# Multi-head attention followed by top-2 mixture-of-experts feed-forward with shared expert

A Trainium2 kernel in raw Bass, and a series of changes to it. Each change is traced through the code, then its result is given.

The kernel handles 2048 rows in 16 groups of 128. It normalizes each group, stacks bf16 high and low parts for the score matmuls, takes row maxima, exponentials and weighted values, and adds the result to the input rows. A shared feed-forward pass runs over every 256 rows, and afterwards each of eight experts gathers its slots, computes its layer and adds its scaled output to `out` with an accumulating indirect DMA. Python lists hold one instruction queue per engine, and generators interleave the stages while the lists are filled. Every ordering between engines is a semaphore mark that a producer's `done=` advances and a consumer's `wait` names. `bank_free` keeps the last such mark for each of the eight PSUM banks, and the SBUF region of the attention stage is later overlaid by the expert buffers.

## The inputs

The reference program's inputs, by name, type and shape:

~~~text
x: float32 [8, 256, 512]
ctx_2048: float32 [8, 256, 512]
itok_B_779_1933: int32 [8]
L0_ffn_gate_w: float32 [512, 8]
L0_ffn_w1: float32 [8, 512, 2048]
L0_ffn_b1: float32 [8, 2048]
L0_ffn_w2: float32 [8, 2048, 512]
L0_ffn_b2: float32 [8, 512]
L0_ffn_wd: float32 [8, 512, 32]
L0_ffn_wu: float32 [8, 32, 512]
L0_ffn_sw1: float32 [512, 2048]
L0_ffn_sb1: float32 [2048]
L0_ffn_sw2: float32 [2048, 512]
L0_ffn_sb2: float32 [512]
L0_ffn_swd: float32 [512, 32]
L0_ffn_swu: float32 [32, 512]
~~~

## The kernel

This version passes the check below. Parts that the changes do not touch are left out, as marked.

~~~python
from contextlib import ExitStack
import concourse.bass as bass
from concourse import mybir
import numpy as np
F32 = mybir.dt.float32
BF16 = mybir.dt.bfloat16
I32 = mybir.dt.int32
ALU = mybir.AluOpType
ACT = mybir.ActivationFunctionType
X_AXIS = mybir.AxisListType.X
P = 128
B, C, L = 8, 256, 512
T, D = B * C, L
HEADS, HD = 8, 32
GROUPS = T // P
GH = P // HD
QT = L // P
SCALE = 1.0 / (64 ** 0.5 * float(np.log(20)))
EPS = 1e-5
E, TOPK, RANK = 8, 2, 32
F = 4 * D
CAP = int(T * 1.25 / E)
SLOTS = TOPK * CAP
CH = SLOTS // P
KB, FB = D // P, F // P
PASS = 256
GPP = PASS // P
DROPPED = 1 << 14
WIDE = RANK * 3
class Signal:
    def __init__(self, sem, step):
        self.sem, self.step, self.value = sem, step, 0
    def now(self):
        return self, self.value
class Queue:
    def __init__(self):
        self.items, self.passed = [], {}
    def wait(self, *marks):
        for signal, value in marks:
            if self.passed.get(signal, 0) < value:
                self.passed[signal] = value
                self.items.append((None, signal.sem, value, None))
    def do(self, instruction, *args, done=None, **kwargs):
        self.items.append((instruction, args, kwargs, done))
        if done is not None:
            done.value += done.step
            return done.now()
    def issue(self, engine):
        for instruction, a, b, done in self.items:
            if instruction is None:
                engine.wait_ge(a, b)
            else:
                issued = instruction(*a, **b)
                if done is not None:
                    issued.then_inc(done.sem, done.step)
def build(nc, x, ctx_in, itok, gate_w, w1, b1, w2, b2, wd, wu, sw1, sb1, sw2, sb2, swd, swu, out):
    stack = ExitStack()
    with stack:
        def sb(name, shape, dt):
            return stack.enter_context(nc.sbuf_tensor(name, shape, dt))
        def signal(name, step=1):
            return Signal(stack.enter_context(nc.semaphore(name)), step)
        def dma_signal(name):
            return signal(name, 16)
# ... lines 65 to 69 left out
        xn_rows = nc.dram_tensor("normed_rows", [T + P, 2 * D], BF16, kind="Internal").ap()
        table = nc.dram_tensor("slot_table", [E * SLOTS, 2], I32, kind="Internal").ap()
# ... lines 72 to 91 left out
        gate = sb("gate", [P, KB, E], F32)
        logits = sb("logits", [P, GROUPS, E], F32)
        slots = sb("slots", [P, E, CH, 2], I32)
        base = nc.sbuf_base
        offset = [base + (-base) % 64]
        region_start = offset[0]
        limit = nc.sbuf_usable_end
        def at(name, shape, dt, size):
            n = size
            for s in shape[1:]:
                n *= s
            t = nc.alloc_sbuf_tensor_at(name, shape, dt, offset=offset[0])
            offset[0] += n + (-n) % 64
            if offset[0] > limit:
                raise ValueError(f"{name} ends at {offset[0]}, {limit} is the limit")
            return t
        xth = [at(f"xth{i}", [P, KB, PASS], BF16, 2) for i in range(2)]
        xtl = [at(f"xtl{i}", [P, KB, PASS], BF16, 2) for i in range(2)]
        NX, NS = 4, 4
        xin = [at(f"xin{i}", [P, L], F32, 4) for i in range(NX)]
        cin = [at(f"cin{i}", [P, L], F32, 4) for i in range(2)]
        xn = at("xn", [P, L], F32, 4)
        routing_start = offset[0]
        QS = [at(f"QS{i}", [P, GH, L], BF16, 2) for i in range(NS)]
        KS = [at(f"KS{i}", [P, GH, L], BF16, 2) for i in range(NS)]
        VT = [at(f"VT{i}", [P, 2, QT, P], BF16, 2) for i in range(2)]
        prob = [at(f"prob{i}", [P, L], F32, 4) for i in range(3)]
        shh, shl = (hidden[:, k * FB * PASS:(k + 1) * FB * PASS].rearrange("p (f n) -> p f n", n=PASS) for k in range(2))
        NPH = 8
        spare = hidden[:, 2 * FB * PASS:2 * FB * PASS + 2 * NPH * L].rearrange("p (n l) -> p n l", l=L)
        ph = [spare[:, i, :] for i in range(NPH)]
        pl = [spare[:, NPH + i, :] for i in range(NPH)]
        split = [hidden[:, 2 * FB * PASS + (2 * NPH + 4 * i) * L:][:, 0:4 * L].rearrange("p (n l) -> p n l", l=L) for i in range(2)]
        rowmax = [at(f"rowmax{i}", [P, GH * QT], F32, 4) for i in range(2)]
        MS = at("MS", [P, GH * QT, HD], BF16, 2)
        rden = at("rden", [P, L], F32, 4)
        x2s = [at(f"x2_{i}", [P, L], F32, 4) for i in range(2)]
        x2r = [at(f"x2r{i}", [P, 2, L], BF16, 2) for i in range(2)]
        x2t = at("x2t", [P, KB, P], F32, 4)
        stat = at("stat", [P, 2, 6], F32, 4)
        mv = at("mv", [P, 2, 4], F32, 4)
        scale_i = at("scale_i", [P, B], I32, 4)
        scale_f = at("scale_f", [P, B], F32, 4)
        scales = at("scales", [P, B], F32, 4)
        offset[0] = region_start
        NST = 3
        stage = [at(f"stage{i}", [P, 2048], F32, 4) for i in range(NST)]
        xg = at("xg", [P, CH, 2 * D], BF16, 2)
        eth = [at(f"eth{i}", [P, KB, SLOTS], BF16, 2) for i in range(2)]
        etl = [at(f"etl{i}", [P, KB, SLOTS], BF16, 2) for i in range(2)]
        PB = stack.enter_context(nc.psum_tensor("banks", [P, 8, 512], F32))
        def bank(i):
            return PB[:, i, :]
        s_const = signal("s_const")
        s_pool = signal("s_pool")
        s_dve = signal("s_dve")
        s_act = signal("s_act")
        s_small = dma_signal("s_small")
        def fill(view, value):
            pool.do(gp.memset, view, value, done=s_pool)
            pool.wait(s_pool.now())
        small = []
        small.append(sp.do(nc.sync.dma_start, scale_i[:, :], itok.rearrange("(a b) -> a b", a=1).partition_broadcast(P).rearrange("p a b -> p (a b)"), done=s_small))
        small.append(sp.do(nc.sync.dma_start, gate[:, :, :], gate_w.rearrange("(k p) e -> p k e", p=P), done=s_small))
        small.append(sp.do(nc.sync.dma_start, b1rows[:, :], b1.rearrange("e (c p) -> (e c) p", p=P), done=s_small))
        small.append(sp.do(nc.sync.dma_start, sb1rows[:, :], sb1.rearrange("(c p) -> c p", p=P), done=s_small))
        small.append(sp.do(nc.sync.dma_start, b2f[0:E, :], b2, done=s_small))
        small.append(sp.do(nc.sync.dma_start, b2f[E:E + 1, :], sb2.rearrange("(a d) -> a d", a=1), done=s_small))
        loaded_small = small[-1]
        fill(ident[:, :], 0.0)
        pool.do(gp.affine_select, out=ident[:, :], in_=ident[:, :], compare_op=ALU.not_equal, fill=1.0,
                base=0, pattern=[[-1, P]], channel_multiplier=1, done=s_pool)
        pool.wait(s_pool.now())
# ... lines 165 to 178 left out
        for queue in (dve, pe, act):
            queue.wait(s_const.now(), constants)
        s_scale = signal("s_scale")
        dve.wait(loaded_small)
# ... lines 183 to 188 left out
        def step(*args, **kwargs):
            mark = dve.do(*args, done=s_dve, **kwargs)
            dve.wait(mark)
            return mark
        def chain():
            last = []
            def link(*args, done=s_dve, **kwargs):
                dve.wait(*last)
                last[:] = [dve.do(*args, done=done, **kwargs)]
                return last[0]
            return link
# ... lines 200 to 209 left out
        dve.do(dv.tensor_copy, b1cols[:, :], bank(3)[:, 0:P], done=s_biasc)
        m_biascols = dve.do(dv.tensor_copy, sb1cols[:, :], bank(3)[:, P:P + FB], done=s_biasc)
        act.wait(m_biascols)
        s_x = [dma_signal(f"s_x{i}") for i in range(NX)]
        s_c = [dma_signal(f"s_c{i}") for i in range(2)]
        s_rstd = signal("s_rstd")
        s_split = signal("s_split")
        s_khi = signal("s_khi")
        s_stack = [dma_signal(f"s_stack{i}") for i in range(NS)]
        s_vt, s_vtc = signal("s_vt"), signal("s_vtc")
        s_phv = signal("s_phv")
        s_S, s_max = signal("s_S"), signal("s_max")
        s_ms, s_mrow, s_mrowc = signal("s_ms"), signal("s_mrow"), signal("s_mrowc")
        s_ST, s_exp, s_ph, s_pl, s_pv = (signal(n) for n in ("s_ST", "s_exp", "s_ph", "s_pl", "s_pv"))
        s_out = signal("s_out")
        s_x1st = [dma_signal(f"s_x1st{i}") for i in range(GROUPS)]
        s_x2, s_x2r = signal("s_x2hi"), signal("s_x2lo")
        s_x2st = [dma_signal(f"s_x2st{i}") for i in range(2)]
        s_x2t, s_x2tc = signal("s_x2t"), signal("s_x2tc")
        s_gate, s_logit, s_xt = signal("s_gate"), signal("s_logit"), signal("s_xt")
        x_loaded, c_loaded, split_done, khi_done, stacked, vt_done = {}, {}, {}, {}, {}, {}
        s_released, st_done, mrow_done, out_done, x1_stored, x2_stored = {}, {}, {}, {}, {}, {}
        xt_ready = {}
        bank_free = {i: m_biascols for i in range(8)}
        def layer_norm(src, dst, k, link):
            link(dv.bn_stats, stat[:, k, :], src)
            yield
            link(dv.bn_aggr, mv[:, k, 0:2], stat[:, k, :])
            yield
            m = link(dv.tensor_scalar, mv[:, k, 2:3], mv[:, k, 1:2], EPS, None, ALU.add)
            pool.wait(m)
            m = pool.do(gp.tensor_tensor, mv[:, k, 3:4], mv[:, k, 2:3], half[:, :], ALU.pow, done=s_rstd)
            yield
            yield
            dve.wait(m)
            link(dv.tensor_scalar, dst, src, mv[:, k, 0:1], mv[:, k, 3:4], ALU.subtract, ALU.mult)
            yield
        def load_group(g):
            rows = slice(P * g, P * g + P)
            if g >= NX:
                sp.wait(x2_done[g - NX], x1_stored[g - NX])
            x_loaded[g] = sp.do(nc.sync.dma_start, xin[g % NX][:, :], x_rows[rows, :], done=s_x[g % NX])
            if g >= 2:
                sp.wait(split_done[g - 2], khi_done[g - 2])
            c_loaded[g] = sp.do(nc.sync.dma_start, cin[g % 2][:, :], ctx_rows[rows, :], done=s_c[g % 2])
        def prepare(g):
# ... lines 256 to 263 left out
            if g:
                dve.wait(split_done[g - 1])
            yield from layer_norm(xin[g % NX][:, :], xn[:, :], 0, link)
            link(dv.tensor_copy, part[:, 0, :], xn[:, :])
            act.wait(c_loaded[g])
            khi_done[g] = act.do(ac.activation, part[:, 2, :], cin[g % 2][:, :], ACT.Copy, done=s_khi)
            yield
            link(dv.tensor_tensor, part[:, 1, :], xn[:, :], part[:, 0, :], ALU.subtract, done=s_split)
            yield
            dve.wait(khi_done[g], c_loaded[g])
            split_done[g] = dve.do(dv.tensor_tensor, part[:, 3, :], cin[g % 2][:, :], part[:, 2, :],
                                   ALU.subtract, done=s_split)
            yield
            if g >= NS:
                sp.wait(st_done[g - NS])
            sp.wait(split_done[g], khi_done[g])
            for dst, parts in ((QS[s], (0, 1, 0)), (KS[s], (2, 2, 3))):
                for k, which in enumerate(parts):
                    for h in range(GH):
                        rows = slice(HD * h, HD * h + HD)
                        sp.do(nc.sync.dma_start, dst[HD * k:HD * k + HD, h, :], part[rows, which, :], done=s_stack[s])
            stacked[g] = s_stack[s].now()
            yield
        def transpose_values(g, b):
            pe.wait(split_done[g], khi_done[g], bank_free[b])
            view = bank(b).bitcast(BF16)
            for k in range(2):
                for t in range(QT):
                    at_ = (k * QT + t) * P
                    pe.do(tr, view[:, at_:at_ + P], split[g % 2][:, 2 + k, t * P:t * P + P], identb[:, :],
                          done=s_vt if (k, t) == (1, QT - 1) else None)
            vt_done[g] = s_vt.now()
            act.wait(vt_done[g])
            if g >= 2:
                act.wait(pv_done[g - 2])
            bank_free[b] = act.do(ac.activation, VT[g % 2][:, :, :, :].rearrange("p a t c -> p (a t c)"), view[:, :],
                                  ACT.Copy, done=s_vtc)
            vtc_done[g] = bank_free[b]
        pv_done, vtc_done = {}, {}
        def score_max(g, i, b):
            h, t = divmod(i, QT)
            s = g % NS
            pe.wait(stacked[g], bank_free[b])
            m = pe.do(mm, bank(b), QS[s][0:96, h, t * P:t * P + P], KS[s][0:96, h, :], start=True, stop=True, done=s_S)
            dve.wait(m)
            bank_free[b] = dve.do(dv.reduce_max, rowmax[g % 2][:, i:i + 1], bank(b), X_AXIS, done=s_max)
        def max_rows(g, b):
# ... lines 311 to 316 left out
            m = dve.do(dv.scalar_tensor_tensor, MS[:, :, 1], mx, -1.0, MS[:, :, 0], ALU.mult, ALU.subtract, done=s_ms)
            pe.wait(m, bank_free[b])
            for t in range(QT):
                for h in range(GH):
# ... lines 321 to 324 left out
            act.wait(mrow_done[g])
            for h in range(GH):
                act.do(ac.activation, QS[s][96:P, h, :], bank(b)[HD * h:HD * h + HD, :], ACT.Copy, done=s_mrowc)
            bank_free[b] = s_mrowc.now()
            mrowc_done[g] = bank_free[b]
        mrowc_done = {}
        tick = {"st": 0}
        ph_mark, pl_mark, ph_read = {}, {}, {}
        def exponentials(g, i, b):
            t, h = divmod(i, GH)
            s, n = g % NS, tick["st"]
            tick["st"] += 1
            pe.wait(stacked[g], mrowc_done[g], bank_free[b])
            m = pe.do(mm, bank(b), KS[s][:, h, t * P:t * P + P], QS[s][:, h, :], start=True, stop=True, done=s_ST)
            act.wait(m)
            if n >= 3:
                act.wait(ph_mark[n - 3], pl_mark[n - 3])
            m = act.do(ac.activation, prob[n % 3][:, :], bank(b), ACT.Exp, scale=scales[:, g // 2:g // 2 + 1], done=s_exp)
            bank_free[b] = m
            if n >= NPH:
                (dve if n % 2 else act).wait(ph_read[n - NPH])
                pool.wait(ph_read[n - NPH])
            if n % 2:
                dve.wait(m)
                ph_mark[n] = dve.do(dv.tensor_copy, ph[n % NPH], prob[n % 3][:, :], done=s_phv)
            else:
                act.wait(m)
                ph_mark[n] = act.do(ac.activation, ph[n % NPH], prob[n % 3][:, :], ACT.Copy, done=s_ph)
            pool.wait(ph_mark[n], m)
            pl_mark[n] = pool.do(gp.tensor_tensor, pl[n % NPH], prob[n % 3][:, :], ph[n % NPH],
                                 ALU.subtract, done=s_pl)
            if i == GH * QT - 1:
                st_done[g] = s_ST.now()
        def weighted_values(g, t, b_out, b_sum):
            n0 = g * GH * QT + t * GH
            v = VT[g % 2]
            pe.wait(vtc_done[g], ph_mark[n0 + GH - 2], ph_mark[n0 + GH - 1], pl_mark[n0 + GH - 1])
            if t == 0:
                pe.wait(bank_free[b_out], bank_free[b_sum])
            work = [(b_sum, None, ph), (b_out, 0, ph), (b_out, 1, ph), (b_sum, None, pl), (b_out, 0, pl)]
            opened = set()
            for k, (b, part, src) in enumerate(work):
                for h in range(GH):
                    cols = slice(HD * h, HD * h + HD)
                    lhsT = ones[:, 0:HD] if part is None else v[:, part, t, cols]
                    last = (k, h) == (len(work) - 1, GH - 1)
                    pe.do(mm, bank(b)[cols, :], lhsT, src[(n0 + h) % NPH],
                          start=t == 0 and b not in opened, stop=t == QT - 1 and k >= 3, done=s_pv if last else None)
                opened.add(b)
            for h in range(GH):
                ph_read[n0 + h] = s_pv.now()
            if t == QT - 1:
                pv_done[g] = s_pv.now()
        def finish_attention(g, b_out, b_sum):
            rows = slice(P * g, P * g + P)
            link = chain()
            dve.wait(pv_done[g])
            if g:
                dve.wait(out_done[g - 1])
            for q in range(QT):
                cols = slice(q * P, q * P + P)
                link(dv.reciprocal, rden[:, cols], bank(b_sum)[:, cols])
                yield
            bank_free[b_sum] = s_dve.now()
            o = xin[g % NX]
            bank_free[b_out] = link(dv.tensor_tensor, rden[:, :], bank(b_out), rden[:, :], ALU.mult)
            yield
            out_done[g] = link(dv.tensor_tensor, o[:, :], o[:, :], rden[:, :], ALU.add, done=s_out)
            sp.wait(out_done[g])
            x1_stored[g] = sp.do(nc.sync.dma_start, out[rows, :], o[:, :], done=s_x1st[g])
            yield
            x2 = x2s[g % 2]
            if g >= 2:
                dve.wait(x2t_done[g - 2])
            yield from layer_norm(o[:, :], x2[:, :], 1, link)
            x2_done[g] = s_dve.now()
            if g >= 2:
                dve.wait(x2_stored[g - 2])
            r = x2r[g % 2]
            link(dv.tensor_copy, r[:, 0, :], x2[:, :])
            yield
            m = link(dv.tensor_tensor, r[:, 1, :], x2[:, :], r[:, 0, :], ALU.subtract, done=s_x2r)
            sp.wait(m)
            x2_stored[g] = sp.do(nc.sync.dma_start, xn_rows[rows, :], r[:, :, :].rearrange("p a d -> p (a d)"), done=s_x2st[g % 2])
            yield
        x2t_done, x2_done = {}, {}
        def transpose_tokens(g, b):
            p, col = g // GPP, (g % GPP) * P
            x2 = x2s[g % 2]
            pe.wait(x2_done[g], bank_free[b])
            for k in range(KB):
                pe.do(tr, bank(b)[:, k * P:k * P + P], x2[:, k * P:k * P + P], ident[:, :], done=s_x2t if k == KB - 1 else None)
            x2t_done[g] = s_x2t.now()
            act.wait(x2t_done[g])
            if g:
                act.wait(xt_ready[g - 1], gate_done[g - 1])
            m = act.do(ac.activation, x2t[:, :, :].rearrange("p k t -> p (k t)"), bank(b), ACT.Copy, done=s_x2tc)
            pe.wait(m)
            for k in range(KB):
                pe.do(mm, bank(b)[:, 0:E], x2t[:, k, :], gate[:, k, :], start=k == 0, stop=k == KB - 1,
                      done=s_gate if k == KB - 1 else None)
            gate_done[g] = s_gate.now()
            hi, lo = xth[p % 2][:, :, col:col + P], xtl[p % 2][:, :, col:col + P]
# ... lines 428 to 430 left out
            step(dv.tensor_copy, hi, x2t[:, :, :])
            xt_ready[g] = dve.do(dv.tensor_tensor, lo, x2t[:, :, :], hi, ALU.subtract, done=s_xt)
            dve.wait(gate_done[g])
            bank_free[b] = dve.do(dv.tensor_copy, logits[:, g, :], bank(b)[:, 0:E], done=s_logit)
        gate_done, pass_up_done = {}, {}
        s_up, s_gelu, s_hh, s_hl = signal("s_up"), signal("s_gelu"), signal("s_hh"), signal("s_hl")
        s_hha, s_hlp = signal("s_hha"), signal("s_hlp")
        s_down, s_y = signal("s_down"), signal("s_y")
        s_yst = [dma_signal(f"s_yst{i}") for i in range(3)]
        count = {"up": 0, "down": 0, "rank": 0}
        gelu_mark, h_split, low_done, y_stored = {}, {}, {}, {}
        low_read = {}
        last_down = [constants]
        w1_ready, w2_ready, wd_ready, wu_ready = {}, {}, {}, {}
        def rank_features(x_hi, x_lo, halves, units):
            n = count["rank"]
            count["rank"] += 1
            b0 = units[count["up"] % len(units)]
            count["up"] += 1
            pe.wait(wd_ready["now"], *[bank_free[b0 + j] for j in range(len(halves))])
            for j, (c0, w) in enumerate(halves):
                k = 0
                for weights, data in ((wdh, x_hi), (wdh, x_lo), (wdl, x_hi)):
                    for kb in range(KB):
                        k += 1
                        pe.do(mm, bank(b0 + j)[0:WIDE, 0:w], weights[:, kb, :], data[:, kb, c0:c0 + w],
                              start=k == 1, stop=k == 3 * KB, done=s_up if (j, k) == (len(halves) - 1, 3 * KB) else None)
            act.wait(s_up.now())
            w, total = halves[0][1], sum(w for _, w in halves)
            if n:
                act.wait(low_done[n - 1])
# ... lines 462 to 467 left out
            if n >= 2:
                dve.wait(low_read[n - 2])
            step(dv.tensor_copy, o[0:WIDE, 0:total], lowf[:, 0:total])
            low_done[n] = step(dv.tensor_tensor, o[HD:2 * HD, 0:total], lowf[HD:2 * HD, 0:total], o[HD:2 * HD, 0:total], ALU.subtract)
            return n
        def up_block(x_hi, x_lo, halves, fb, units, bias, hh, hl, shared=False):
            n = count["up"]
            count["up"] += 1
            b0 = units[n % len(units)]
            pe.wait(w1_ready["now"][fb // 4], *[bank_free[b0 + j] for j in range(len(halves))])
            f0 = fb * P
            k = 0
            for weights, data in ((w1h, x_hi), (w1h, x_lo), (w1l, x_hi)):
                for kb in range(KB):
                    k += 1
                    for j, (c0, w) in enumerate(halves):
                        pe.do(mm, bank(b0 + j)[:, 0:w], weights[:, kb, f0:f0 + P], data[:, kb, c0:c0 + w],
                              start=k == 1, stop=k == 3 * KB, done=s_up if (j, k) == (len(halves) - 1, 3 * KB) else None)
            act.wait(s_up.now())
            w, total = halves[0][1], sum(w for _, w in halves)
            ring = 4 if total <= SLOTS // 2 else 2
            if n - ring in h_split:
                act.wait(h_split[n - ring])
            h_out = hf[n % 2][:, (n % ring) // 2 * total:][:, 0:total]
            m = act.do(ac.activation, h_out.rearrange("p (j w) -> p j w", w=w),
                       PB[:, b0:b0 + len(halves), 0:w], ACT.Gelu, bias=bias, done=s_gelu)
            for j in range(len(halves)):
                bank_free[b0 + j] = m
            if shared:
                act.wait(m, last_down[0])
                m = act.do(ac.activation, hh[:, fb, 0:total], h_out, ACT.Copy, done=s_hha)
                pool.wait(m, last_down[0])
                h_split[n] = pool.do(gp.tensor_tensor, hl[:, fb, 0:total], h_out, hh[:, fb, 0:total],
                                     ALU.subtract, done=s_hlp)
            else:
                dve.wait(m, last_down[0])
                dve.wait(dve.do(dv.tensor_copy, hh[:, fb, 0:total], h_out, done=s_hh))
                h_split[n] = dve.do(dv.tensor_tensor, hl[:, fb, 0:total], h_out, hh[:, fb, 0:total],
                                    ALU.subtract, done=s_hl)
            return n
        def down_chunk(c, first_up, rank_n, ybanks, store, hh, hl):
            n = count["down"]
            count["down"] += 1
            b = ybanks[n % len(ybanks)]
            cols = slice(c * P, c * P + P)
            pe.wait(bank_free[b], low_done[rank_n], wu_ready["now"])
            pe.do(mm, bank(b), low[rank_n % 2][:, cols], wus[:, :], start=True, stop=False)
            for fb in range(FB):
                pe.wait(h_split[first_up + fb], w2_ready["now"][fb // 4])
                for k, (a, w) in enumerate(((hh, w2h), (hh, w2l), (hl, w2h))):
                    last = (fb, k) == (FB - 1, 2)
                    pe.do(mm, bank(b), a[:, fb, cols], w[:, fb, :], start=False, stop=last, done=s_down if last else None)
                yield
            last_down[0] = down = s_down.now()
            yield
            act.wait(down)
            if n >= 3:
                act.wait(y_stored[n - 3])
            bank_free[b], y_stored[n] = store(n, b)
        s_stage = [dma_signal(f"s_stage{i}") for i in range(NST)]
        s_wd, s_wu = dma_signal("s_wd"), dma_signal("s_wu")
        s_rankb = dma_signal("s_rankb")
        s_whi, s_wlo = signal("s_whi"), signal("s_wlo")
        count["stage"] = 0
        stage_free = {}
        def load_weights(stages, src, dst_hi, dst_lo, written_over):
            n = count["stage"]
            count["stage"] += 1
            i = n % len(stages)
            sp.wait(*stage_free.get(i, []))
            a, w = src.shape[1], src.shape[2]
            buf = stages[i].rearrange("p (a w) -> p a w", w=w)
            m = sp.do(nc.sync.dma_start, buf, src, done=s_stage[i])
            def split_them():
                act.wait(m, *written_over)
                hi = act.do(ac.activation, dst_hi, buf, ACT.Copy, done=s_whi)
                dve.wait(m, hi, *written_over)
                lo = dve.do(dv.tensor_tensor, dst_lo, buf, dst_hi, ALU.subtract, done=s_wlo)
                stage_free[i] = [hi, lo]
                return lo
            return split_them
        def w1_quarter(stages, w, q, written_over):
            cols = slice(q * 512, q * 512 + 512)
            return load_weights(stages, w.rearrange("(k p) f -> p k f", p=P)[:, :, cols], w1h[:, :, cols], w1l[:, :, cols], written_over)
        def w2_quarter(stages, w, q, written_over):
            rows = slice(q * 4, q * 4 + 4)
            return load_weights(stages, w.rearrange("(k p) d -> p k d", p=P)[:, rows, :], w2h[:, rows, :], w2l[:, rows, :], written_over)
        def rank_down_weights(w, written_over):
            sp.wait(written_over, *stage_free.get("wd", []))
            m = sp.do(nc.sync.dma_start, wdf[:, :, :], w.rearrange("(k p) r -> p k r", p=P), done=s_wd)
            dve.wait(m, written_over)
            for j in range(3):
                step(dv.tensor_copy, wdh[:, :, j * RANK:(j + 1) * RANK], wdf[:, :, :])
            for j in range(3):
                step(dv.tensor_tensor, wdl[:, :, j * RANK:(j + 1) * RANK], wdf[:, :, :], wdh[:, :, j * RANK:(j + 1) * RANK], ALU.subtract)
            stage_free["wd"] = [s_dve.now()]
            wd_ready["now"] = s_dve.now()
        def rank_up_weights(w, bias_row, written_over):
            sp.wait(written_over, m_b2, *stage_free.get("wu", []))
            for j in range(3):
                sp.do(nc.sync.dma_start, wuf[j * RANK:(j + 1) * RANK, :], w, done=s_wu)
            wu_loaded = s_wu.now()
            for j in range(3):
                sp.do(nc.sync.dma_start, wus[96 + j:97 + j, :], b2parts[bias_row:bias_row + 1, j, :], done=s_rankb)
            dve.wait(wu_loaded, written_over)
            step(dv.tensor_copy, wus[0:WIDE, :], wuf[:, :])
            m = step(dv.tensor_tensor, wus[64:96, :], wuf[64:96, :], wus[64:96, :], ALU.subtract)
            stage_free["wu"] = [m]
            dve.wait(s_rankb.now())
            wu_ready["now"] = m
            pe.wait(s_rankb.now())
        hstage = [hidden[:, k * FB * PASS:(k + 1) * FB * PASS].bitcast(F32) for k in range(2)]
        def shared_weights():
            w1_ready["now"], w2_ready["now"] = [], []
            quarters = [(w1_quarter, sw1, q, w1_ready) for q in range(4)] + [(w2_quarter, sw2, q, w2_ready) for q in range(4)]
            loads = [f(hstage, w, q, [constants]) for f, w, q, _ in quarters[:2]]
            yield
            for k, quarter in enumerate(quarters):
                quarter[3]["now"].append(loads[k]())
                if k + 2 < len(quarters):
                    f, w, q, _ = quarters[k + 2]
                    loads.append(f(hstage, w, q, [constants]))
                yield
            rank_down_weights(swd, constants)
            rank_up_weights(swu, E, constants)
            yield
        added = {}
        def store_shared(p, c):
            def store(n, b):
                y = yout[n % 3]
                m = act.do(ac.activation, y[:, :], bank(b), ACT.Copy, scale=0.2, done=s_y)
                rows = slice((p * GPP + c) * P, (p * GPP + c) * P + P)
                pool.wait(m, x1_stored[p * GPP + c])
                return m, pool.do(gp.dma_start, out[rows, :], y[:, :], accum_op=ALU.add, done=s_yst[n % 3])
            return store
        FFN_BANKS = [6, 7]
        pass_state = {}
        def shared_up(p):
            hi, lo = xth[p % 2], xtl[p % 2]
            pe.wait(*[xt_ready[p * GPP + i] for i in range(GPP)])
            halves = [(0, PASS)]
            r = rank_features(hi, lo, halves, FFN_BANKS)
            pass_state[p] = (count["up"], r)
            yield
            for fb in range(FB):
                up_block(hi, lo, halves, fb, FFN_BANKS, sb1cols[:, fb:fb + 1], shh, shl, shared=True)
                yield
            pass_up_done[p] = s_up.now()
        def shared_down(p):
            first, r = pass_state[p]
            for c in range(GPP):
                yield from down_chunk(c, first, r, FFN_BANKS, store_shared(p, c), shh, shl)
            low_read[r] = last_down[0]
        def without_exponentials(w):
            side = finish_attention(2 * w - 1, *PV_BANKS[1]) if w >= 1 else iter(())
            for k, g in enumerate((2 * w, 2 * w + 1)):
                if g < GROUPS:
                    transpose_values(g, 3 if k else 6)
                for i in range(GH * QT):
# ... lines 627 to 663 left out
        def together(main, other, ratio):
            owed = 0.0
            for _ in main:
                owed += ratio
                while owed >= 1:
                    owed -= 1
                    next(other, None)
            for _ in other:
                pass
        PV_BANKS = [(4, 5), (2, 3)]
# ... lines 674 to 680 left out
        LAST = GROUPS // 2
# ... lines 682 to 731 left out
        def wide(ap):
            return ap.unsqueeze(2).to_broadcast([P, GROUPS, E])
        def over_groups(ap):
            return ap.unsqueeze(1).to_broadcast([P, GROUPS, E])
# ... lines 736 to 757 left out
        s_place = signal("s_place")
        pe.wait(s_dve.now(), bank_free[7])
        n_all = GROUPS * TOPK * E
        pe.do(mm, bank(7)[:, 0:n_all], before[:, :], onehotb[:, :, :].rearrange("p g k -> p (g k)"), start=True, stop=False)
# ... lines 762 to 790 left out
        HALVES = [(0, CAP), (CAP, CAP)]
        E_UNITS, E_YBANKS, E_TR = [0, 2], [4, 5], [6, 7]
# ... lines 793 to 797 left out
        def gather(e):
            pool.wait(m_slots, filled, *rows_stored)
            if e:
                pool.wait(et_mark[e - 1])
            for c in range(CH):
                pool.do(gp.indirect_dma_start, out=xg[:, c, :], out_offset=None, in_=xn_rows,
                        in_offset=bass.IndirectOffsetOnAxis(ap=slots[:, e, c, 0:1], axis=0), bounds_check=T + P - 1,
                        oob_is_err=True, done=s_gather)
            gathered[e] = s_gather.now()
        gathered, et_mark = {}, {}
        def transpose_slots(e):
# ... lines 809 to 812 left out
            for c in range(CH):
                b = E_TR[c % 2]
                pe.wait(bank_free[b])
                view = bank(b).bitcast(BF16)
                for j in range(2 * KB):
# ... lines 818 to 828 left out
        def store_expert(e, c):
            def store(n, b):
                y = yout[n % 3]
                act.wait(m_slots)
                m = act.do(ac.activation, y[:, :], bank(b), ACT.Copy, scale=slots[:, e, c, 1:2].bitcast(F32), done=s_y)
                pool.wait(m, filled, *[s.now() for s in s_yst])
                return m, pool.do(gp.indirect_dma_start, out=out, out_offset=bass.IndirectOffsetOnAxis(ap=slots[:, e, c, 0:1], axis=0),
                                  in_=y[:, :], in_offset=None, bounds_check=T + P - 1, oob_is_err=True, compute_op=ALU.add,
                                  done=s_yst[n % 3])
            return store
# ... lines 839 to 842 left out
        LEAD = NST - 1
        pending = []
        def next_quarter(written_over):
            while len(pending) < len(order) and len(pending) <= quarter_at[0] + LEAD:
                _, f, w, q = order[len(pending)]
                pending.append(f(stages, w, q, []))
            quarter_at[0] += 1
            act.wait(written_over)
            dve.wait(written_over)
            return pending[quarter_at[0] - 1]()
        quarter_at = [0]
# ... lines 854 to 856 left out
        for e in range(E):
# ... lines 858 to 883 left out
            low_read[r] = last_down[0]
        sp.wait(*[s.now() for s in s_yst + s_x1st + s_x2st + [s_fill, s_scatter]])
        block = stack.enter_context(nc.Block())
        @block.sync
        def _(engine):
            sp.issue(engine)
        @block.gpsimd
        def _(engine):
            pool.issue(engine)
        @block.scalar
        def _(engine):
            act.issue(engine)
        @block.vector
        def _(engine):
            dve.issue(engine)
        @block.tensor
        def _(engine):
            pe.issue(engine)
_INPUTS = ["x", "ctx_2048", "itok_B_779_1933", "L0_ffn_gate_w", "L0_ffn_w1", "L0_ffn_b1", "L0_ffn_w2", "L0_ffn_b2",
           "L0_ffn_wd", "L0_ffn_wu", "L0_ffn_sw1", "L0_ffn_sb1", "L0_ffn_sw2", "L0_ffn_sb2", "L0_ffn_swd", "L0_ffn_swu"]
def kernel(**inputs):
# ... lines 905 to 908 left out
    for name in _INPUTS:
        a = np.ascontiguousarray(inputs[name])
        arrays[f"in_{name}"] = a
        args.append(nc.dram_tensor(f"in_{name}", a.shape, mybir.dt.from_np(a.dtype), kind="ExternalInput").ap())
    out = nc.dram_tensor("out_rows", (T + P, D), F32, kind="ExternalOutput").ap()
# ... lines 914 to 917 left out
~~~

## The check

Each version is built for the chip and then run in the instruction-level simulator with its race detector on. The run must end, and the outputs must be finite and agree with the reference within bounds. A version can fail by a data race (a PSUM bank conflict among them), a semaphore race, a deadlock, NaN or inf, wrong values, a read of memory that it has not written, or a refusal by the build. The simulator fills memory that was never written with NaN and refuses most reads of bytes that still belong to an earlier tile.

## Change 1, to the kernel above

~~~diff
--- before.py
+++ after.py
@@ -230,7 +230,7 @@
         x_loaded, c_loaded, split_done, khi_done, stacked, vt_done = {}, {}, {}, {}, {}, {}
         s_released, st_done, mrow_done, out_done, x1_stored, x2_stored = {}, {}, {}, {}, {}, {}
         xt_ready = {}
-        bank_free = {i: m_biascols for i in range(8)}
+        bank_free = {i: constants for i in range(8)}
         def layer_norm(src, dst, k, link):
             link(dv.bn_stats, stat[:, k, :], src)
             yield
@@ -437,6 +437,7 @@
         s_hha, s_hlp = signal("s_hha"), signal("s_hlp")
         s_down, s_y = signal("s_down"), signal("s_y")
         s_yst = [dma_signal(f"s_yst{i}") for i in range(3)]
+        b2_parts_ready = []
         count = {"up": 0, "down": 0, "rank": 0}
         gelu_mark, h_split, low_done, y_stored = {}, {}, {}, {}
         low_read = {}
~~~

The change starts every entry of bank_free at the constants mark instead of m_biascols, and adds a list, b2_parts_ready, that is empty and not yet used. Two things are to be checked: whether PE's first later write to bank(3) follows the DVE copies into b1cols and sb1cols, and whether every other bank used during setup is drained before its first reuse.

Both setup copies out of bank(3) carry `done=s_biasc`, and `m_biascols` is taken from the second, so it counts both. The next line is `act.wait(m_biascols)`, which puts every later Scalar instruction behind the two reads. One of those is the activation in `prepare` that gives `khi_done[g]`. `transpose_values`, called with bank 3 for the second group of a pair, begins with `pe.wait(split_done[g], khi_done[g], bank_free[b])`. PE has already waited for `constants`, so the new entry adds nothing, yet `khi_done[g]` cannot be reached before `m_biascols`. PE's first later write to bank(3), in `max_rows` for group 0, stands behind PE's wait on `khi_done[0]` in `transpose_values`, and therefore follows both copies.

For the other banks the old entry was also `m_biascols`, and the printed waits on `bank_free` are all on PE. `score_max` and `exponentials` wait for `stacked[g]`, whose DMAs are issued after `sp.wait(split_done[g], khi_done[g])`. `weighted_values` waits for `vtc_done[g]`, a Scalar mark, `transpose_tokens` for `x2_done[g]`, set behind `dve.wait(pv_done[g])`, and `shared_up` for `xt_ready`, set in `transpose_tokens`. Each bank's first reuse still comes after `m_biascols`, the point that the old entry required.

Verdict: it passes the check.

Result: the version passed the check.

## Change 2, to the kernel above

~~~diff
--- before.py
+++ after.py
@@ -222,7 +222,7 @@
         s_ms, s_mrow, s_mrowc = signal("s_ms"), signal("s_mrow"), signal("s_mrowc")
         s_ST, s_exp, s_ph, s_pl, s_pv = (signal(n) for n in ("s_ST", "s_exp", "s_ph", "s_pl", "s_pv"))
         s_out = signal("s_out")
-        s_x1st = [dma_signal(f"s_x1st{i}") for i in range(GROUPS)]
+        s_x1st = [dma_signal(f"s_x1st{i}") for i in range(2)]
         s_x2, s_x2r = signal("s_x2hi"), signal("s_x2lo")
         s_x2st = [dma_signal(f"s_x2st{i}") for i in range(2)]
         s_x2t, s_x2tc = signal("s_x2t"), signal("s_x2tc")
@@ -391,7 +391,7 @@
             yield
             out_done[g] = link(dv.tensor_tensor, o[:, :], o[:, :], rden[:, :], ALU.add, done=s_out)
             sp.wait(out_done[g])
-            x1_stored[g] = sp.do(nc.sync.dma_start, out[rows, :], o[:, :], done=s_x1st[g])
+            x1_stored[g] = sp.do(nc.sync.dma_start, out[rows, :], o[:, :], done=s_x1st[g % 2])
             yield
             x2 = x2s[g % 2]
             if g >= 2:
~~~

The change replaces the one semaphore per group in s_x1st by two, which the stores of xin to out use in turn by g % 2. Two things are to be checked: whether the store of group g - 2 has fully landed before that of group g is issued on the same semaphore, and whether each wait on x1_stored[g] still proves that group's own store complete.

`GROUPS` is 16, so each of the two semaphores takes eight stores of 16 counts. `s_x1st[1]` serves groups 1, 3, 5 and on to 15: the mark of group 13 is 7 × 16 = 112 and that of group 15 is 128. Before its store, `finish_attention` makes the sync queue wait for `out_done[g]`, a Vector mark of the group's own result. `load_group` waits for `x1_stored[g - NX]`, and at group 15 that is `x1_stored[11]`. Neither holds the store of group 15 until that of group 13 has landed.

`store_shared` makes Pool wait for `x1_stored[p * GPP + c]`; p = 6 and c = 1 give 112 on `s_x1st[1]`. The Trainium skill, in "DMA: Bandwidth & Descriptors", states that a DMA's engines finish independently, each adding one, so a second DMA in flight can fill the first one's count. The earlier six stores give 96, and early counts from group 15 can replace missing ones from group 13. Pool may then accumulate into rows of `out` that group 13's store is still writing, so the wait no longer proves that store complete.

Verdict: it fails with a semaphore race.

Result: the version failed with a semaphore race.

~~~text
SemaphoreRace: Pool (I-2199) waits for semaphore $136 s_x1st1 >= 112, which can be met by SP (I-687) (incremented it to 112) and also by SP (I-695) (incremented it to 128): on hardware the wait may pass after either.
~~~

## Change 3, to the kernel above

~~~diff
--- before.py
+++ after.py
@@ -277,13 +277,12 @@
             if g >= NS:
                 sp.wait(st_done[g - NS])
             sp.wait(split_done[g], khi_done[g])
-            for dst, parts in ((QS[s], (0, 1, 0)), (KS[s], (2, 2, 3))):
-                for k, which in enumerate(parts):
-                    for h in range(GH):
-                        rows = slice(HD * h, HD * h + HD)
+            for h in range(GH):
+                rows = slice(HD * h, HD * h + HD)
+                for dst, parts in ((QS[s], (0, 1, 0)), (KS[s], (2, 2, 3))):
+                    for k, which in enumerate(parts):
                         sp.do(nc.sync.dma_start, dst[HD * k:HD * k + HD, h, :], part[rows, which, :], done=s_stack[s])
             stacked[g] = s_stack[s].now()
-            yield
         def transpose_values(g, b):
             pe.wait(split_done[g], khi_done[g], bank_free[b])
             view = bank(b).bitcast(BF16)
@@ -342,14 +341,10 @@
             m = act.do(ac.activation, prob[n % 3][:, :], bank(b), ACT.Exp, scale=scales[:, g // 2:g // 2 + 1], done=s_exp)
             bank_free[b] = m
             if n >= NPH:
-                (dve if n % 2 else act).wait(ph_read[n - NPH])
+                act.wait(ph_read[n - NPH])
                 pool.wait(ph_read[n - NPH])
-            if n % 2:
-                dve.wait(m)
-                ph_mark[n] = dve.do(dv.tensor_copy, ph[n % NPH], prob[n % 3][:, :], done=s_phv)
-            else:
-                act.wait(m)
-                ph_mark[n] = act.do(ac.activation, ph[n % NPH], prob[n % 3][:, :], ACT.Copy, done=s_ph)
+            act.wait(m)
+            ph_mark[n] = act.do(ac.activation, ph[n % NPH], prob[n % 3][:, :], ACT.Copy, done=s_ph)
             pool.wait(ph_mark[n], m)
             pl_mark[n] = pool.do(gp.tensor_tensor, pl[n % NPH], prob[n % 3][:, :], ph[n % NPH],
                                  ALU.subtract, done=s_pl)
@@ -358,7 +353,7 @@
         def weighted_values(g, t, b_out, b_sum):
             n0 = g * GH * QT + t * GH
             v = VT[g % 2]
-            pe.wait(vtc_done[g], ph_mark[n0 + GH - 2], ph_mark[n0 + GH - 1], pl_mark[n0 + GH - 1])
+            pe.wait(vtc_done[g], ph_mark[n0 + GH - 1], pl_mark[n0 + GH - 1])
             if t == 0:
                 pe.wait(bank_free[b_out], bank_free[b_sum])
             work = [(b_sum, None, ph), (b_out, 0, ph), (b_out, 1, ph), (b_sum, None, pl), (b_out, 0, pl)]
~~~

The change issues the stacking DMAs head by head, drops prepare's final yield, and makes every ph copy on the Scalar engine, with one ph_mark wait fewer in weighted_values. Two things are to be checked: whether ph_mark[n0 + GH - 1] covers all GH ph slots that PE reads, and whether stacked[g] counts every DMA into QS[s] and KS[s] before score_max uses it.

Each `exponentials` call now makes its copy on the Scalar engine with `done=s_ph`, one count per tick, so `ph_mark[n]` stands at n + 1. `GH` is 4: `weighted_values` reads slots n0 to n0 + 3 and waits for a count of n0 + 4. The Trainium skill, in "TensorE: Matmul & The Clock Gate", states that ACT is strict FIFO, so this count includes the three copies before it. The dropped wait would now name the same semaphore, one lower. Reuse is held too: `act.wait(ph_read[n - NPH])` is on the queue that writes `ph`, and `prob[n % 3]` is rewritten after `ph_mark[n - 3]` and `pl_mark[n - 3]`.

In `prepare`, four heads, two destinations and three parts still make 24 DMAs, 384 counts on `s_stack[s]`, into disjoint bands and heads. `stacked[g]` is taken after the loops, and `score_max` waits for it. Group g - 4 cannot mix in, since `st_done[g - NS]` comes from a matmul behind PE's wait on `stacked[g - NS]`. The dropped `yield` stood after that assignment, so the same generator step queues the DMAs.

Verdict: it passes the check.

Result: the version passed the check.
